# Start-up rework: conditioning row broadcast by PE, layernorm statistics on GpSimd, per-chunk `wk` loads with a chunk-major first K projection, and early x tiles staged in unused `h1` space

A Trainium2 kernel in raw Bass for eight cores, reviewed for correctness before it was run.

## The reference

~~~python
import numpy as np
import jax
import jax.numpy as jnp
def _softmax(x, axis=-1):
    return jax.nn.softmax(x, axis=axis)
def _gelu(x):
    return jax.nn.gelu(x, approximate=True)
def _silu(x):
    return jax.nn.silu(x)
def _sigmoid(x):
    return jax.nn.sigmoid(x)
def _layernorm(x, axis=-1, eps=1e-5):
    m = jnp.mean(x, axis=axis, keepdims=True)
    v = jnp.var(x, axis=axis, keepdims=True)
    return (x - m) / jnp.sqrt(v + eps)
def _scatter_add(tgt, idx, src, axis=0):
    return tgt.at[idx].add(src)
def _segment_sum(src, seg, n):
    return jax.ops.segment_sum(src, seg, n)
kernel_name = 'mk_adaln_d1_jaxref_1024_ee6137'
def setup_inputs(seed: int = 0):
    np.random.seed(seed)
    _w = jnp.asarray
    def _L0_attn_setup():
        import math
        import jax, jax.numpy as jnp
        import numpy as np
        EMB = 1024
        HEADS = 16
        HEAD_DIM = EMB // HEADS
        def _srms_norm(x, eps=1e-12):
            dtype = x.dtype
            xf = x.astype(jnp.float32)
            scale = 1.0 / math.sqrt(x.shape[-1])
            n = jnp.linalg.norm(xf * scale, axis=-1, keepdims=True)
            return (xf / jnp.maximum(n, eps)).astype(dtype)
        key = jax.random.key(seed)
        ks = jax.random.split(key, 6)
        b, l = (4, 4096)
        x = jax.random.normal(ks[0], (b, l, EMB), dtype=jnp.float32)
        std = math.sqrt(2.0 / (EMB + EMB))
        Wq = jax.random.normal(ks[1], (EMB, EMB), dtype=jnp.float32) * std
        Wk = jax.random.normal(ks[2], (EMB, EMB), dtype=jnp.float32) * std
        Wv = jax.random.normal(ks[3], (EMB, EMB), dtype=jnp.float32) * std
        Wu = jax.random.normal(ks[4], (EMB, EMB), dtype=jnp.float32) * std
        Wo = jax.random.normal(ks[5], (EMB, EMB), dtype=jnp.float32) * std
        return {'x': x, 'Wq': Wq, 'Wk': Wk, 'Wv': Wv, 'Wu': Wu, 'Wo': Wo}
    _L0_attn_in = _L0_attn_setup()
    def _L0_ffn_setup():
        import jax, jax.numpy as jnp
        import numpy as np
        QMAX = 127.0
        EPS = 1e-08
        def _quantize_per_token(x):
            amax = jnp.clip(jnp.max(jnp.abs(x), axis=-1, keepdims=True), EPS, None)
            scale = amax / QMAX
            x_q = jnp.clip(jnp.round(x / scale), -128, 127)
            return (x_q, scale)
        def _quantize_per_channel(w):
            amax = jnp.clip(jnp.max(jnp.abs(w), axis=-1, keepdims=True), EPS, None)
            scale = amax / QMAX
            w_q = jnp.clip(jnp.round(w / scale), -128, 127)
            return (w_q, scale)
        key = jax.random.key(seed)
        k1, k2, k3 = jax.random.split(key, 3)
        B, S, DIN, DOUT = (8, 4096, 1024, 1024)
        x = jax.random.normal(k1, (B, S, DIN), dtype=jnp.float32)
        weight = jax.random.normal(k2, (DOUT, DIN), dtype=jnp.float32) * 0.02
        bias = jax.random.normal(k3, (DOUT,), dtype=jnp.float32)
        return {'x': x, 'weight': weight, 'bias': bias}
    _L0_ffn_in = _L0_ffn_setup()
    _L0_c = _w((lambda *s: np.random.randn(*s).astype(np.float32) * 0.05)(8, 1024))
    _L0_wmod = _w((lambda *s: np.random.randn(*s).astype(np.float32) * 0.05)(1024, 6 * 1024) * (1024 ** -0.5))
    _d = {
        "L0_attn_x": _L0_attn_in["x"],
        "L0_attn_Wq": _L0_attn_in["Wq"],
        "L0_attn_Wk": _L0_attn_in["Wk"],
        "L0_attn_Wv": _L0_attn_in["Wv"],
        "L0_attn_Wu": _L0_attn_in["Wu"],
        "L0_attn_Wo": _L0_attn_in["Wo"],
        "L0_ffn_weight": _L0_ffn_in["weight"],
        "L0_ffn_bias": _L0_ffn_in["bias"],
        "L0_c": _L0_c,
        "L0_wmod": _L0_wmod,
    }
    _x0 = _d["L0_attn_x"]
    _d["L0_attn_x"] = jax.random.normal(jax.random.fold_in(jax.random.key(seed), 1), (8, 2048, 1024), dtype=_x0.dtype)
    del _x0
    return _d
def reference(L0_attn_x, L0_attn_Wq, L0_attn_Wk, L0_attn_Wv, L0_attn_Wu, L0_attn_Wo, L0_ffn_weight, L0_ffn_bias, L0_c, L0_wmod):
    def _L0_attn_ref(x, Wq, Wk, Wv, Wu, Wo):
        import math
        import jax, jax.numpy as jnp
        import numpy as np
        EMB = 1024
        HEADS = 16
        HEAD_DIM = EMB // HEADS
        def _srms_norm(x, eps=1e-12):
            dtype = x.dtype
            xf = x.astype(jnp.float32)
            scale = 1.0 / math.sqrt(x.shape[-1])
            n = jnp.linalg.norm(xf * scale, axis=-1, keepdims=True)
            return (xf / jnp.maximum(n, eps)).astype(dtype)
        b, l, d = x.shape
        h, hd = (HEADS, HEAD_DIM)
        scale = math.sqrt(hd)
        def proj(W):
            return jnp.einsum('bld,ed->ble', x, W).reshape(b, l, h, hd).transpose(0, 2, 1, 3)
        q = jax.nn.relu(proj(Wq)) / scale
        k = jax.nn.relu(proj(Wk)) / scale
        v = proj(Wv)
        u = jax.nn.silu(proj(Wu))
        kv = jnp.einsum('bhlk,bhlv->bhkv', k, v)
        out = jnp.einsum('bhlk,bhkv->bhlv', q, kv)
        out = _srms_norm(out) * u
        out = out.transpose(0, 2, 1, 3).reshape(b, l, d)
        return jnp.einsum('bld,ed->ble', out, Wo)
    def _L0_ffn_ref(x, weight, bias):
        import jax, jax.numpy as jnp
        import numpy as np
        QMAX = 127.0
        EPS = 1e-08
        def _quantize_per_token(x):
            amax = jnp.clip(jnp.max(jnp.abs(x), axis=-1, keepdims=True), EPS, None)
            scale = amax / QMAX
            x_q = jnp.clip(jnp.round(x / scale), -128, 127)
            return (x_q, scale)
        def _quantize_per_channel(w):
            amax = jnp.clip(jnp.max(jnp.abs(w), axis=-1, keepdims=True), EPS, None)
            scale = amax / QMAX
            w_q = jnp.clip(jnp.round(w / scale), -128, 127)
            return (w_q, scale)
        B, S, DIN = x.shape
        w_q, w_scale = _quantize_per_channel(weight.astype(jnp.float32))
        x_flat = x.reshape(-1, DIN).astype(jnp.float32)
        x_q, x_scale = _quantize_per_token(x_flat)
        out = jnp.matmul(x_q, w_q.T) * x_scale * w_scale.T
        out = out.reshape(B, S, -1) + bias
        return out.astype(x.dtype)
    x = L0_attn_x
    mod = (_silu(L0_c) @ L0_wmod).reshape(L0_c.shape[0], 6, 1, -1)
    sa, ca, ga, sb, cb, gb = (mod[:, 0], mod[:, 1], mod[:, 2], mod[:, 3], mod[:, 4], mod[:, 5])
    ga = (2 * (ga >= 0) - 1) * jnp.maximum(jnp.abs(ga), 0.25)
    gb = (2 * (gb >= 0) - 1) * jnp.maximum(jnp.abs(gb), 0.25)
    h = _layernorm(x, axis=-1) * (1 + ca) + sa
    x = x + ga * _L0_attn_ref(h, L0_attn_Wq, L0_attn_Wk, L0_attn_Wv, L0_attn_Wu, L0_attn_Wo)
    h = _layernorm(x, axis=-1) * (1 + cb) + sb
    x = x + gb * _L0_ffn_ref(h, L0_ffn_weight, L0_ffn_bias)
    return x
~~~

## The kernel before

This version passed the check below.

~~~python
import math
import numpy as np
import concourse.bass as bass
import concourse.mybir as mybir
from concourse.bass_utils import run_bass_kernel_spmd
F32 = mybir.dt.float32
BF16 = mybir.dt.bfloat16
F16 = mybir.dt.float16
AF = mybir.ActivationFunctionType
ALU = mybir.AluOpType
AX = mybir.AxisListType.X
D = 1024
T = 2048
NT = 4
NG = 16
NC = 8
HALF = 1536.0
UP = 1024.0
XR = 5
SR = 3
class Queue:
    def __init__(self, nc, name):
        self.sem = nc.alloc_semaphore("s_" + name)
        self.items = []
        self.n = 0
    def do(self, fn, *after, inc=True):
        self.items.append(([t for t in after if t is not None], fn, self.sem if inc else None, 1))
        if inc:
            self.n += 1
        return (self.sem, self.n)
    def dma(self, slot, out, in_, *after, add=False):
        slot.n += 16
        how = {"accum_op": ALU.add} if add else {}
        self.items.append(([t for t in after if t is not None],
                           lambda e: e.dma_start(out=out, in_=in_, **how), slot.sem, 16))
        return (slot.sem, slot.n)
    def emit(self, eng):
        seen = {}
        for after, fn, sem, step in self.items:
            need = {}
            for s, v in after:
                if v > need.get(s.name, (s, 0))[1]:
                    need[s.name] = (s, v)
            for s, v in need.values():
                if v > seen.get(s.name, 0):
                    eng.wait_ge(s, v)
                    seen[s.name] = v
            if fn is None:
                continue
            ins = fn(eng)
            if sem is not None:
                ins.then_inc(sem, step)
class Slot:
    def __init__(self, nc, name):
        self.sem = nc.alloc_semaphore("d_" + name)
        self.n = 0
def build_nc():
    nc = bass.Bass("TRN2", target_bir_lowering=False,
                   detect_race_conditions=False)
    def dram(name, shape, dt=F32, kind="ExternalInput"):
        return nc.dram_tensor(name, shape, dt, kind=kind)
    d_x = dram("x_tm", [T, D])
    d_w = {w: dram(w, [128, 2, NC, 512]) for w in ("wk", "wv", "wq", "wu")}
    d_wo = dram("wo", [128, NC, D])
    d_fw = dram("ffn_w", [128, NC, D])
    d_fb = dram("ffn_b", [1, D])
    d_c = dram("c_col", [128, NC])
    d_cr = dram("c_row", [1, D])
    d_wa = dram("wmod_a", [128, NC, 2 * D])
    d_wb = dram("wmod_b", [128, 4, NC, D])
    d_idb = dram("ident_bf", [128, 128], BF16)
    d_idh = dram("ident_h", [128, 128], F16)
    d_blk = dram("blocks_bf", [128, 128], BF16)
    d_out = dram("out_tm", [T, D], kind="ExternalOutput")
    BASE, CAP = 17440, 229368
    size = {F32: 4, BF16: 2, F16: 2}
    cur = [BASE]
    def sb(name, shape, dt=F32, at=None):
        nbytes = int(np.prod(shape[1:])) * size[dt]
        off = cur[0] if at is None else at
        if at is None:
            cur[0] = off + ((nbytes + 31) // 32) * 32
        assert off + nbytes <= CAP, f"SBUF overflow: {name} {off + nbytes - CAP}"
        return nc.alloc_sbuf_tensor_at(name, list(shape), dt, offset=off)
    h1_at = cur[0]
    h1 = sb("h1", [128, NT, NC, 512], BF16)
    wk_at = cur[0]
    wk = sb("wk_s", [128, 2, NC, 512], BF16)
    wv_at = cur[0]
    wv = sb("wv_s", [128, 2, NC, 512], BF16)
    wq_at = cur[0]
    wq = sb("wq_s", [128, 2, NC, 512], BF16)
    wu = sb("wu_s", [128, 2, NC, 512], BF16)
    wo = sb("wo_s", [128, NC, D], BF16)
    stage_at = cur[0]
    stage = [sb(f"stage{j}", [128, 2048]) for j in range(SR)]
    accb = sb("accb", [128, D])
    big = sb("big", [128, 512])
    row_g = sb("row_g", [128, D])
    rows_at = cur[0]
    row_cb = sb("row_cb", [128, D])
    row_sb = sb("row_sb", [128, D])
    row_gbb = sb("row_gbb", [128, D])
    xr = [sb(f"xr{j}", [128, D]) for j in range(XR)]
    tmp_at = cur[0]
    xh = [sb(f"xh{j}", [128, D], BF16) for j in range(4)]
    kT = [sb(f"kT{j}", [128, D], BF16) for j in range(4)]
    vT = [sb(f"vT{j}", [128, D], BF16) for j in range(4)]
    tmp_end = cur[0]
    wa = [sb(f"wa{j}", [128, 2048], at=wq_at + 8192 * j) for j in range(NC)]
    silr = sb("silr", [128, D], at=rows_at)
    junk = sb("junk", [128, D], at=rows_at + 4096)
    kT1 = [sb(f"kT1{j}", [128, D], BF16, at=h1_at + 24576 + 2048 * j) for j in range(4)]
    id_b = sb("id_b", [128, 128], BF16)
    id_h = sb("id_h", [128, 128], F16)
    blk = sb("blk", [128, 128], BF16)
    on_f = sb("on_f", [128, 128])
    c_col = sb("c_s", [128, NC])
    silc = sb("silc", [128, NC])
    sa_c = sb("sa_c", [128, NC])
    ca_c = sb("ca_c", [128, NC])
    ca1 = sb("ca1", [128, NC])
    ws_c = sb("ws_c", [128, NC])
    wm_c = sb("wm_c", [128, NC])
    wr_c = sb("wr_c", [128, NC])
    cst = sb("cst", [128, 4])
    halfc, nhalf, mhalf, upc = (cst[:, j:j + 1] for j in range(4))
    bn6 = [sb(f"bn6_{j}", [128, 12]) for j in range(4)]
    mv = [sb(f"mv{j}", [128, 2]) for j in range(4)]
    rt = [sb(f"rt{j}", [128, 1]) for j in range(4)]
    nmr = [sb(f"nmr{j}", [128, 1]) for j in range(4)]
    b6 = [sb(f"b6_{j}", [128, 12]) for j in range(2)]
    m2 = [sb(f"m2_{j}", [128, 2]) for j in range(2)]
    s2 = [sb(f"s2_{j}", [128, 2]) for j in range(2)]
    sq = [sb(f"sq_{j}", [128, 1]) for j in range(2)]
    nm = [sb(f"nm_{j}", [128, 1]) for j in range(2)]
    ve = [sb(f"ve{j}", [128, 1]) for j in range(2)]
    r2 = [sb(f"r2_{j}", [128, 1]) for j in range(2)]
    am = [sb(f"am{j}", [128, 1]) for j in range(2)]
    xs = [sb(f"xs{j}", [128, 1]) for j in range(4)]
    rs = [sb(f"rs{j}", [128, 1]) for j in range(2)]
    kv_bd = sb("kv_bd", [128, NC, 128], BF16)
    fq = sb("fq", [128, NC, D], BF16, at=wk_at)
    q_s = sb("q_s", [128, NC, 512], BF16, at=wv_at)
    u_s = [sb("u_s0", [128, NC, 512], BF16, at=wv_at + 8192),
           sb("u_s1", [128, NC, 512], BF16, at=tmp_at + 8192)]
    wi = [sb(f"wi{j}", [128, D], F16, at=tmp_at + 2048 * j) for j in range(8)]
    xq = [sb(f"xq{j}", [128, D], F16, at=stage_at + 16384 + 2048 * j) for j in range(2)]
    xqT = [sb(f"xqT{j}", [128, NC, 128], BF16, at=stage_at + 20480 + 2048 * j) for j in range(2)]
    osq = [sb(f"osq{j}", [128, 512], BF16, at=tmp_at + 16384 + 1024 * j) for j in range(2)]
    rn = [sb(f"rn{j}", [128, 512], F32, at=tmp_at + 18432 + 2048 * j) for j in range(2)]
    scr = sb("scr", [128, D], BF16, at=tmp_at + 22528)
    assert tmp_at + 24576 <= tmp_end
    h2 = [sb(f"h2_{j}", [128, D], F32, at=stage_at + 4096 * j) for j in range(4)]
    pb = [nc.alloc_psum_tensor(f"pb{i}", [128, 512], F32) for i in range(8)]
    def bank16(i, dt=BF16):
        return pb[i][:].bitcast(dt)
    PE, DVE, ACT, POOL, SP = (Queue(nc, n) for n in ("pe", "dve", "act", "pool", "sp"))
    sl_x = {POOL: [Slot(nc, f"x{j}") for j in range(XR)],
            SP: [Slot(nc, f"xb{j}") for j in range(XR)]}
    sl_f = [Slot(nc, f"fill{j}") for j in range(NT)]
    sl_o = [Slot(nc, f"o{j}") for j in range(XR)]
    sl_y = [Slot(nc, f"y{j}") for j in range(4)]
    sl_s = [Slot(nc, f"st{j}") for j in range(SR)]
    sl_a = [Slot(nc, f"a{j}") for j in range(NC)]
    sl_w = {(w, hf): Slot(nc, f"{w}{hf}") for w in ("wk", "wv", "wq", "wu") for hf in range(2)}
    sl_c = Slot(nc, "const")
    sl_k = Slot(nc, "const2")
    sl_r = Slot(nc, "crow")
    sl_b = Slot(nc, "bias")
    x_tok = {}
    x_free = {}
    def load_x(q, key, g, after):
        s = key % XR
        x_tok[key] = q.dma(sl_x[q][s], xr[s][:],
                           bass.AP(d_x, g * 128 * D, [[D, 128], [1, D]]), *after)
    w_tok = {}
    def load_w(w, dst, hf, *after):
        w_tok[w, hf] = POOL.dma(sl_w[w, hf], dst[:, hf],
                                bass.AP(d_w[w], hf * NC * 512,
                                        [[2 * NC * 512, 128], [512, NC], [1, 512]]), *after)
    st_n = [0]
    st_tok = {}
    st_free = {}
    wa_free = {}
    def load_stage(src, off, row, *after):
        n = st_n[0]
        st_n[0] += 1
        st_tok[n] = SP.dma(sl_s[n % SR], stage[n % SR][:],
                           bass.AP(src, off, [[row, 128], [1, 2048]]),
                           st_free.get(n - SR), wa_free[NC - 1], *after)
        return n
    t_c = SP.dma(sl_c, c_col[:], d_c.ap())
    t_cr = SP.dma(sl_r, silr[:], bass.AP(d_cr, 0, [[0, 128], [1, D]]))
    SP.dma(sl_k, id_b[:], d_idb.ap())
    SP.dma(sl_k, id_h[:], d_idh.ap())
    t_const = SP.dma(sl_k, blk[:], d_blk.ap())
    wa_tok = [SP.dma(sl_a[dc], wa[dc][:],
                     bass.AP(d_wa, dc * 2 * D, [[NC * 2 * D, 128], [1, 2048]])) for dc in range(NC)]
    t_ones = DVE.do(lambda e: e.memset(on_f[:], 1.0))
    t_half = DVE.do(lambda e: e.memset(halfc, HALF))
    t_half = DVE.do(lambda e: e.memset(nhalf, -HALF))
    t_up = DVE.do(lambda e: e.memset(upc, math.log(UP)))
    t_mh = DVE.do(lambda e: e.memset(mhalf, -0.5))
    t_kvz = DVE.do(lambda e: e.memset(kv_bd[:], 0.0))
    t_silr = ACT.do(lambda e: e.activation(out=silr[:], in_=silr[:], func=AF.Silu), t_cr)
    t_silc = ACT.do(lambda e: e.activation(out=silc[:], in_=c_col[:], func=AF.Silu), t_c)
    for g in range(4):
        load_x(POOL, g, g, ())
    load_w("wk", wk, 0, wa_tok[4])
    load_w("wk", wk, 1)
    xh_tok = {}
    tp_tok = {}
    ev_tok = {}
    t_mod_a = [None]
    def xhat(g):
        i, j = divmod(g, 4)
        x = xr[g % XR]
        for hf in range(2):
            t = DVE.do(lambda e, hf=hf: e.bn_stats(
                out=bn6[j][:, 6 * hf:6 * hf + 6], in_=x[:, 512 * hf:512 * hf + 512]), x_tok[g])
        t = DVE.do(lambda e: e.bn_aggr(out=mv[j][:], in_=bn6[j][:]), t)
        t = DVE.do(lambda e: e.tensor_scalar_add(out=rt[j][:], in0=mv[j][:, 1:2], scalar1=1e-5),
                   t, xh_tok.get(g - 4))
        t = DVE.do(lambda e: e.reciprocal(out=rt[j][:], in_=rt[j][:]), t)
        t = ACT.do(lambda e: e.activation(out=rt[j][:], in_=rt[j][:], func=AF.Sqrt), t)
        t = DVE.do(lambda e: e.scalar_tensor_tensor(out=nmr[j][:], in0=mv[j][:, 0:1], scalar=-1.0,
                                                    in1=rt[j][:], op0=ALU.mult, op1=ALU.mult), t)
        xh_tok[g] = x_free[g] = ACT.do(lambda e: e.activation(
            out=xh[j][:], in_=x[:], func=AF.Identity, scale=rt[j][:, 0:1], bias=nmr[j][:, 0:1]),
            t, tp_tok.get((i - 1, 3)))
    def transp(i, c):
        bank = bank16(2 + c % 2)
        for d in range(2):
            dc = 2 * c + d
            for j in range(4):
                tp = PE.do(lambda e, d=d, dc=dc, j=j: e.transpose(
                    out=bank[:, 512 * d + 128 * j:512 * d + 128 * j + 128],
                    in_=xh[j][:, 128 * dc:128 * dc + 128], identity=id_b[:]),
                    xh_tok[4 * i + j], t_const,
                    ev_tok.get((i, 2 * c - 3)) if c >= 2 else ev_tok.get((i - 1, 2 * c + 5)),
                    inc=(d == 1 and j == 3))
        tp_tok[i, c] = tp
        if i == 0:
            t = ACT.do(lambda e: e.copy(
                out=h1[:, i, 2 * c:2 * c + 2],
                in_=bank.rearrange("p (c o) -> p c o", c=2)), tp)
            ev_tok[i, 2 * c] = ev_tok[i, 2 * c + 1] = t
            return
        for d in range(2):
            dc = 2 * c + d
            ev_tok[i, dc] = ACT.do(lambda e, d=d, dc=dc: e.activation(
                out=h1[:, i, dc], in_=bank[:, 512 * d:512 * d + 512], func=AF.Identity,
                scale=ca1[:, dc:dc + 1], bias=sa_c[:, dc:dc + 1]), tp, t_mod_a[0],
                kv_tok.get((1, 3)) if i == 3 else None)
    ring = {"banks": [4, 5, 6], "n": 0, "free": {}}
    def take():
        b = ring["banks"][ring["n"] % len(ring["banks"])]
        ring["n"] += 1
        return b, ring["free"].get(b)
    def mm8(lhs, rhs, bank, *after, each=None):
        for dc in range(NC):
            t = PE.do(lambda e, dc=dc: e.matmul(pb[bank][:], lhs(dc), rhs(dc),
                                                start=(dc == 0), stop=(dc == NC - 1)),
                      *after, each(dc) if each else None, inc=(dc == NC - 1))
        return t
    k_tok, v_tok, kv_tok = {}, {}, {}
    kp_tok, vp_tok = {}, {}
    def kbuf(i, j):
        return kT1[j] if i == 1 else kT[j]
    def kproj(i, hf, j):
        b, free = take()
        t = kp_tok[i] = mm8(lambda dc: h1[:, i, dc, 128 * j:128 * j + 128], lambda dc: wk[:, hf, dc],
                            b, free, w_tok["wk", hf], each=lambda dc: ev_tok[i, dc])
        k_tok[i, j] = ring["free"][b] = ACT.do(lambda e: e.activation(
            out=kbuf(i, j)[:, 512 * hf:512 * hf + 512], in_=pb[b][:], func=AF.Relu, scale=0.125),
            t, kv_tok.get((0 if i == 2 else i - 1, j)) if i != 1 else None)
    def vproj(i, hf, j):
        b, free = take()
        t = vp_tok[i] = mm8(lambda dc: h1[:, i, dc, 128 * j:128 * j + 128], lambda dc: wv[:, hf, dc],
                            b, free, w_tok["wv", hf])
        v_tok[i, j] = ring["free"][b] = ACT.do(lambda e: e.copy(
            out=vT[j][:, 512 * hf:512 * hf + 512], in_=pb[b][:]), t, kv_tok.get((i - 1, j)))
    def kvprod(i, j):
        for p in range(NC):
            t = PE.do(lambda e, p=p: e.matmul(
                pb[p // 4][:, 128 * (p % 4):128 * (p % 4) + 128],
                kbuf(i, j)[:, 128 * p:128 * p + 128], vT[j][:, 128 * p:128 * p + 128],
                start=(i == 0 and j == 0 and p % 4 == 0),
                stop=(i == NT - 1 and j == 3 and p % 4 == 3)),
                k_tok[i, j], v_tok[i, j], inc=(p == NC - 1))
        kv_tok[i, j] = t
    b7 = [None]
    row_tok = {}
    t_acc = [None]
    acc_free = [None]
    big_free = [None]
    fold_tok = [None]
    t_gate = [None]
    def mod_piece(v, c):
        n = load_stage(d_wb, (v * NC + 2 * c) * D, 4 * NC * D, t_gate[0])
        s = stage[n % SR]
        for d in range(2):
            dc = 2 * c + d
            if dc == 0:
                t = DVE.do(lambda e, d=d: e.tensor_scalar(
                    out=accb[:], in0=s[:, 1024 * d:1024 * d + 1024], scalar1=silc[:, 0:1],
                    scalar2=None, op0=ALU.mult), st_tok[n], acc_free[0])
            else:
                t = DVE.do(lambda e, d=d, dc=dc: e.scalar_tensor_tensor(
                    out=accb[:], in0=s[:, 1024 * d:1024 * d + 1024], scalar=silc[:, dc:dc + 1],
                    in1=accb[:], op0=ALU.mult, op1=ALU.add), st_tok[n], t_acc[0])
            t_acc[0] = t
        st_free[n] = t
    def mod_row(v, hf):
        sl = slice(512 * hf, 512 * hf + 512)
        t = PE.do(lambda e: e.matmul(pb[7][:], on_f[:], accb[:, sl], start=True, stop=True),
                  t_acc[0], t_ones, b7[0])
        acc_free[0] = t
        if v == 1:
            t = DVE.do(lambda e: e.tensor_copy(out=row_sb[:, sl], in_=pb[7][:]), t)
        elif v == 2:
            t = DVE.do(lambda e: e.tensor_scalar_add(out=row_cb[:, sl], in0=pb[7][:], scalar1=1.0), t)
        else:
            dst = row_g[:, sl]
            t1 = DVE.do(lambda e: e.tensor_scalar(out=dst, in0=pb[7][:], scalar1=0.0, scalar2=2.0,
                                                  op0=ALU.is_ge, op1=ALU.mult), t, fold_tok[0])
            t2 = DVE.do(lambda e: e.scalar_tensor_tensor(out=big[:], in0=dst, scalar=1.0, in1=pb[7][:],
                                                         op0=ALU.subtract, op1=ALU.mult),
                        t1, big_free[0])
            t1 = DVE.do(lambda e: e.tensor_scalar_max(out=big[:], in0=big[:], scalar1=0.25), t2)
            t = DVE.do(lambda e: e.scalar_tensor_tensor(out=dst, in0=dst, scalar=1.0, in1=big[:],
                                                        op0=ALU.subtract, op1=ALU.mult), t1)
            b7[0] = t2
            row_tok[v, hf] = t
            big_free[0] = t
            return
        b7[0] = t
        row_tok[v, hf] = t
    def wo_piece(c):
        n = load_stage(d_wo, 2 * c * D, NC * D)
        s = stage[n % SR]
        for d in range(2):
            t = DVE.do(lambda e, d=d: e.tensor_tensor(
                out=wo[:, 2 * c + d], in0=s[:, 1024 * d:1024 * d + 1024], in1=row_g[:], op=ALU.mult),
                st_tok[n], row_tok[0, 0], row_tok[0, 1])
        st_free[n] = t
        fold_tok[0] = t
    fw_n, fw_tok, wi_free, fq_tok = {}, {}, {}, {}
    def ffn_quant(ec):
        c, d = divmod(ec, 2)
        if d == 0:
            fw_n[c] = load_stage(d_fw, 2 * c * D, NC * D)
        n = fw_n[c]
        w = stage[n % SR][:, 1024 * d:1024 * d + 1024]
        t = DVE.do(lambda e: e.tensor_reduce(
            out=wm_c[:, ec:ec + 1], in_=w, axis=AX, op=ALU.max, apply_absolute_value=True), st_tok[n])
        t = DVE.do(lambda e: e.tensor_scalar(
            out=ws_c[:, ec:ec + 1], in0=wm_c[:, ec:ec + 1], scalar1=1e-8, scalar2=1.0 / 127.0,
            op0=ALU.max, op1=ALU.mult), t)
        t = DVE.do(lambda e: e.reciprocal(out=wr_c[:, ec:ec + 1], in_=ws_c[:, ec:ec + 1]), t)
        fw_tok[ec] = DVE.do(lambda e: e.tensor_scalar(
            out=wi[ec][:], in0=w, scalar1=wr_c[:, ec:ec + 1], scalar2=HALF,
            op0=ALU.mult, op1=ALU.add), t, tp_tok[NT - 1, 3],
            kv_tok[NT - 1, 3] if ec > 3 else None)
        if d:
            st_free[n] = fw_tok[ec]
    def ffn_transp(ec):
        bank = bank16(7, F16)
        for ic in range(NC):
            tp = PE.do(lambda e, ic=ic: e.transpose(
                out=bank[:, 128 * ic:128 * ic + 128], in_=wi[ec][:, 128 * ic:128 * ic + 128],
                identity=id_h[:]), fw_tok[ec], b7[0], t_const, inc=(ic == NC - 1))
        wi_free[ec] = tp
        b7[0] = fq_tok[ec] = ACT.do(lambda e: e.activation(
            out=fq[:, :, 128 * ec:128 * ec + 128],
            in_=bank.rearrange("p (c o) -> p c o", c=NC), func=AF.Identity, bias=nhalf),
            tp, t_half, kp_tok[NT - 1])
    def wa_sum(dc):
        t = None
        for col, k in ((ca_c, 0), (sa_c, 1)):
            t = DVE.do(lambda e, col=col, k=k: e.scalar_tensor_tensor(
                out=junk[:], in0=wa[dc][:, D * k:D * k + D], scalar=1.0, in1=silr[:],
                op0=ALU.mult, op1=ALU.mult, accum_out=col[:, dc:dc + 1]), wa_tok[dc], t_silr, t,
                wa_free.get(dc - 1))
        wa_free[dc] = t
        t_mod_a[0] = DVE.do(lambda e: e.tensor_scalar_add(
            out=ca1[:, dc:dc + 1], in0=ca_c[:, dc:dc + 1], scalar1=1.0), t)
    def scale(dc):
        ev_tok[0, dc] = DVE.do(lambda e: e.tensor_scalar(
            out=h1[:, 0, dc], in0=h1[:, 0, dc], scalar1=ca1[:, dc:dc + 1], scalar2=sa_c[:, dc:dc + 1],
            op0=ALU.mult, op1=ALU.add), ev_tok[0, dc], t_mod_a[0])
    for dc in range(4):
        wa_sum(dc)
        xhat(dc)
    for c in range(4):
        transp(0, c)
    for dc in range(4, NC):
        wa_sum(dc)
        if dc == 5:
            for d in range(5):
                scale(d)
        if dc > 5:
            scale(dc - 1)
    scale(NC - 1)
    for g in range(4, 9):
        load_x(POOL, g, g, (x_free.get(g - XR),))
    load_w("wv", wv, 0)
    t_gate[0] = w_tok["wv", 0]
    mods = []
    for v in (0, 1, 2, 3):
        for c in range(4):
            mods.append(lambda v=v, c=c: mod_piece(v, c))
        if v == 3:
            mods.append(lambda: None)
        mods.append(lambda v=v: [mod_row(v, hf) for hf in range(2)])
        if v == 0:
            for c in range(4):
                mods.append(lambda c=c: wo_piece(c))
    def more_x(g, *weights):
        load_x(POOL, g, g, (x_free[g - XR],))
        for w, dst, hf in weights:
            load_w(w, dst, hf, wa_free[NC - 1])
    eight = [(hf, j) for hf in range(2) for j in range(4)]
    for n, (hf, j) in enumerate(eight):
        kproj(0, hf, j)
        if n >= 4:
            xhat(n)
    for g in (9, 10):
        more_x(g)
    load_w("wv", wv, 1)
    more_x(11)
    for c in range(4):
        transp(1, c)
    for n, (hf, j) in enumerate(eight):
        kproj(1, hf, j)
    for n, (hf, j) in enumerate(eight):
        vproj(0, hf, j)
        if n < 4:
            xhat(8 + n)
            if n == 0:
                more_x(12, ("wu", wu, 0), ("wu", wu, 1))
        if n >= 5:
            kvprod(0, n - 5)
        if n % 2:
            mods.pop(0)()
    for n, (hf, j) in enumerate(eight):
        vproj(1, hf, j)
        if n == 0:
            kvprod(0, 3)
        if n >= 5:
            kvprod(1, n - 5)
        if n < 4:
            transp(2, n)
        if n % 2:
            mods.pop(0)()
    for n, (hf, j) in enumerate(eight):
        kproj(2, hf, j)
        if n == 0:
            kvprod(1, 3)
        if n < 4:
            if n:
                more_x(12 + n, *([("wq", wq, n - 1)] if n < 3 else []))
            xhat(12 + n)
        if n % 2:
            mods.pop(0)()
    for n, (hf, j) in enumerate(eight):
        vproj(2, hf, j)
        if n >= 5:
            kvprod(2, n - 5)
        if n < 4:
            transp(3, n)
        if n % 2:
            mods.pop(0)()
    for n, (hf, j) in enumerate(eight):
        kproj(3, hf, j)
        if n == 0:
            kvprod(2, 3)
        if n % 2:
            mods.pop(0)()
    fquant = [lambda ec=ec: ffn_quant(ec) for ec in range(NC)]
    for n, (hf, j) in enumerate(eight):
        vproj(3, hf, j)
        if n >= 5:
            kvprod(3, n - 5)
        if mods:
            mods.pop(0)()
    u_tok, q_tok, ou_tok, o_tok = {}, {}, {}, {}
    w_done, f_done = {}, {}
    o_free, s_free = {}, {}
    osq_tok, ln_tok, rn_tok, ot_tok, s_tok = {}, {}, {}, {}, {}
    t_kv = [None]
    x_t, u_bank = {}, {}
    def qproj(i, ec):
        b, free = take()
        t = mm8(lambda dc: wq[:, ec // 4, dc, 128 * (ec % 4):128 * (ec % 4) + 128],
                lambda dc: h1[:, i, dc], b, free, w_tok["wq", ec // 4])
        if i == 0:
            q_tok[i, ec] = ring["free"][b] = DVE.do(lambda e: e.tensor_scalar(
                out=q_s[:, ec], in0=pb[b][:], scalar1=0.0, scalar2=0.125, op0=ALU.max, op1=ALU.mult),
                t, vp_tok[NT - 1])
            return
        q_tok[i, ec] = ring["free"][b] = ACT.do(lambda e: e.activation(
            out=q_s[:, ec], in_=pb[b][:], func=AF.Relu, scale=0.125), t, vp_tok[NT - 1],
            ou_tok.get((i - 1, ec)))
    def uproj(i, ec):
        b, free = take()
        t = mm8(lambda dc: wu[:, ec // 4, dc, 128 * (ec % 4):128 * (ec % 4) + 128],
                lambda dc: h1[:, i, dc], b, free, w_tok["wu", ec // 4])
        u_bank[i, ec] = b, t
    def usilu(i, ec):
        b, t = u_bank[i, ec]
        u_tok[i, ec] = ring["free"][b] = ACT.do(lambda e: e.activation(
            out=u_s[i % 2][:, ec], in_=pb[b][:], func=AF.Silu), t, vp_tok[NT - 1], kv_tok[NT - 1, 3],
            w_done.get(4 * (i - 2) + 3), wi_free[NC - 1] if i else None)
        ou_tok[i, ec] = DVE.do(lambda e: e.tensor_tensor(
            out=u_s[i % 2][:, ec], in0=q_s[:, ec], in1=u_s[i % 2][:, ec], op=ALU.mult),
            ot_tok[8 * i + ec], u_tok[i, ec])
    def ohead(i, p):
        b = p % 2
        n = 8 * i + p
        o_tok[i, p] = PE.do(lambda e: e.matmul(pb[b][:], kv_bd[:, p], q_s[:, p], start=True, stop=True),
                            q_tok[i, p], t_kv[0], o_free.get(b))
        osq_tok[n] = ACT.do(lambda e: e.activation(out=osq[n % 2][:], in_=pb[b][:], func=AF.Square,
                                                   scale=UP),
                            o_tok[i, p], s_tok.get(n - 2), kv_tok[NT - 1, 3])
    def shead(i, p):
        b = p % 2
        n = 8 * i + p
        s_tok[n] = PE.do(lambda e: e.matmul(pb[2][:], blk[:], osq[n % 2][:], start=True, stop=True),
                         osq_tok[n], ln_tok.get(n - 1), t_const, ev_tok[NT - 1, 7])
        ln_tok[n] = t = ACT.do(lambda e: e.activation(
            out=rn[n % 2][:], in_=pb[2][:], func=AF.Ln, scale=1.0 / 64.0),
            s_tok[n], ot_tok.get(n - 2))
        rn_tok[n] = ACT.do(lambda e: e.activation(
            out=rn[n % 2][:], in_=rn[n % 2][:], func=AF.Exp, scale=-0.5, bias=upc), t, t_up)
        ot_tok[n] = o_free[b] = DVE.do(lambda e: e.scalar_tensor_tensor(
            out=q_s[:, p], in0=rn[n % 2][:], scalar=1e12, in1=pb[b][:],
            op0=ALU.min, op1=ALU.mult), rn_tok[n], o_tok[i, p])
    def last_head(i):
        shead(i, 7)
        usilu(i, 0)
    def xunit(i, n):
        if n < 8:
            qproj(i, n)
            if n > 1:
                shead(i, n - 2)
            if n:
                ohead(i, n - 1)
        else:
            uproj(i, n - 8)
            if n == 8:
                shead(i, 6)
                ohead(i, 7)
                if i == 0:
                    last_head(0)
            else:
                usilu(i, n - 8)
    xq_tok, xqT_tok, y_tok, t_tok = {}, {}, {}, {}
    h_tok, hb_tok, r_tok, am_tok, x_p, sq_tok = {}, {}, {}, {}, {}, {}
    acts = {}
    def wproj(g, hf, act=False):
        i, j = divmod(g, 4)
        x = xr[(NG + g) % XR]
        a = g % 2
        acts[g] = act
        b, free = take()
        t = mm8(lambda dc: u_s[i % 2][:, dc, 128 * j:128 * j + 128],
                lambda dc: wo[:, dc, 512 * hf:512 * hf + 512], b, free, ou_tok[i, 7], fold_tok[0])
        w_done[g] = t
        sl = slice(512 * hf, 512 * hf + 512)
        if act:
            x_t[g, hf] = ring["free"][b] = DVE.do(lambda e: e.scalar_tensor_tensor(
                out=x[:, sl], in0=pb[b][:], scalar=1.0, in1=x[:, sl], op0=ALU.mult, op1=ALU.add,
                accum_out=s2[a][:, hf:hf + 1]), t, x_tok[NG + g])
        else:
            x_t[g, hf] = ring["free"][b] = DVE.do(lambda e: e.tensor_tensor(
                out=x[:, sl], in0=pb[b][:], in1=x[:, sl], op=ALU.add), t, x_tok[NG + g])
    def norm1(g):
        x = xr[(NG + g) % XR]
        a = g % 2
        if acts[g]:
            t = DVE.do(lambda e: e.tensor_scalar(
                out=nm[a][:], in0=s2[a][:, 0:1], scalar1=s2[a][:, 1:2], scalar2=-1.0 / D,
                op0=ALU.add, op1=ALU.mult), x_t[g, 0], x_t[g, 1])
            sq_tok[g] = ACT.do(lambda e: e.activation(
                out=scr[:], in_=x[:], func=AF.Square, bias=nm[a][:, 0:1], accum_out=sq[a][:]),
                t, kv_tok[NT - 1, 3])
            tv, var, k = sq_tok[g], sq[a], 1.0 / D
            mean, op = nm[a], ALU.add
        else:
            for hf in range(2):
                t = DVE.do(lambda e, hf=hf: e.bn_stats(out=b6[a][:, 6 * hf:6 * hf + 6],
                                                      in_=x[:, 512 * hf:512 * hf + 512]), x_t[g, hf])
            t = DVE.do(lambda e: e.bn_aggr(out=m2[a][:], in_=b6[a][:]), t)
            tv, var, k = t, m2[a][:, 1:2], 1.0
            mean, op = m2[a], ALU.subtract
        tv = POOL.do(lambda e: e.tensor_scalar(out=ve[a][:], in0=var[:, 0:1], scalar1=k, scalar2=1e-5,
                                               op0=ALU.mult, op1=ALU.add), tv)
        r_tok[g] = POOL.do(lambda e: e.tensor_tensor(out=r2[a][:], in0=ve[a][:], in1=mhalf,
                                                     op=ALU.pow), tv, t_mh, hb_tok.get(g - 2))
        h_tok[g] = DVE.do(lambda e: e.scalar_tensor_tensor(
            out=h2[g % 4][:], in0=x[:], scalar=mean[:, 0:1], in1=row_cb[:], op0=op, op1=ALU.mult),
            row_tok[2, 1], y_out.get(g - 4), t, fw_tok[7])
    def norm2(g):
        a = g % 2
        h = h2[g % 4]
        t = hb_tok[g] = DVE.do(lambda e: e.scalar_tensor_tensor(
            out=h[:], in0=h[:], scalar=r2[a][:, 0:1], in1=row_sb[:],
            op0=ALU.mult, op1=ALU.add), h_tok[g], r_tok[g], row_tok[1, 1])
        t = DVE.do(lambda e: e.tensor_reduce(out=am[a][:], in_=h[:], axis=AX, op=ALU.max,
                                             apply_absolute_value=True), t)
        t = DVE.do(lambda e: e.tensor_scalar(out=xs[g % 4][:], in0=am[a][:], scalar1=1e-8,
                                             scalar2=1.0 / 127.0, op0=ALU.max, op1=ALU.mult),
                   t, y_tok.get(g - 4))
        am_tok[g] = DVE.do(lambda e: e.reciprocal(out=rs[a][:], in_=xs[g % 4][:]),
                           t, xq_tok.get(g - 2))
    def quant(g):
        a = g % 2
        xq_tok[g] = ACT.do(lambda e: e.activation(
            out=xq[a][:], in_=h2[g % 4][:], func=AF.Identity, scale=rs[a][:, 0:1], bias=halfc),
            am_tok[g], t_half, t_tok.get(g - 2), fw_tok[NC - 1])
    def tquant(g):
        a = g % 2
        bank = bank16(7, F16)
        for ic in range(NC):
            tp = PE.do(lambda e, ic=ic: e.transpose(
                out=bank[:, 128 * ic:128 * ic + 128], in_=xq[a][:, 128 * ic:128 * ic + 128],
                identity=id_h[:]), xq_tok[g], b7[0], inc=(ic == NC - 1))
        t_tok[g] = tp
        b7[0] = xqT_tok[g] = ACT.do(lambda e: e.activation(
            out=xqT[a][:], in_=bank.rearrange("p (c o) -> p c o", c=NC), func=AF.Identity,
            bias=nhalf), tp, f_done.get(g - 2), fw_tok[NC - 1])
    def fproj(g, hf):
        key = NG + g
        x = xr[key % XR]
        a = g % 2
        b, free = take()
        sl = slice(512 * hf, 512 * hf + 512)
        t = mm8(lambda ic: xqT[a][:, ic], lambda ic: fq[:, ic, sl], b, free, xqT_tok[g], fq_tok[7])
        f_done[g] = t
        y_tok[g] = ring["free"][b] = DVE.do(lambda e: e.scalar_tensor_tensor(
            out=h2[g % 4][:, sl], in0=pb[b][:], scalar=xs[g % 4][:, 0:1], in1=row_g[:, sl],
            op0=ALU.mult, op1=ALU.mult), t, row_tok["gws"])
        if hf:
            y_out[g] = POOL.dma(sl_y[g % 4], out_rows(g), h2[g % 4][:], y_tok[g], x_out[g], add=True)
    y_out, x_out, fill_tok = {}, {}, {}
    def out_rows(g):
        return bass.AP(d_out, g * 128 * D, [[D, 128], [1, D]])
    def fill():
        for i in range(NT):
            fill_tok[i] = SP.dma(sl_f[i], bass.AP(d_out, i * 512 * D, [[D, 128], [128 * D, 4], [1, D]]),
                                 bass.AP(row_gbb, 0, [[D, 128], [0, 4], [1, D]]), row_tok["gbb"])
    def residual(g):
        key = NG + g
        x_out[g] = POOL.dma(sl_o[key % XR], out_rows(g), xr[key % XR][:], x_t[g, 0], x_t[g, 1],
                            fill_tok[g // 4], add=True)
        if g + XR < NG:
            load_x(SP, key + XR, g + XR, (x_out[g], h_tok[g], sq_tok.get(g)))
    kvprod(NT - 1, 3)
    for b in range(2):
        for s in range(2):
            src = bass.AP(pb[b], 64 * s * 512 + 64 * s, [[512, 64], [128, 4], [1, 64]])
            t_kv[0] = DVE.do(lambda e, b=b, s=s, src=src: e.tensor_copy(
                out=kv_bd[64 * s:64 * s + 64, 4 * b:4 * b + 4, 64 * s:64 * s + 64], in_=src),
                kv_tok[NT - 1, 3], t_kvz)
    o_free[0] = o_free[1] = t_kv[0]
    ring["banks"] = [4, 5, 6, 3]
    ring["n"] = 0
    ring["free"][3] = ev_tok[NT - 1, 7]
    for g in range(XR):
        load_x(SP, NG + g, g, (x_free.get(NG + g - XR),))
    t_bias = SP.dma(sl_b, row_gbb[:], bass.AP(d_fb, 0, [[0, 128], [1, D]]))
    def last_rows():
        row_tok["gbb"] = DVE.do(lambda e: e.tensor_tensor(out=row_gbb[:], in0=row_gbb[:], in1=row_g[:],
                                                          op=ALU.mult), t_bias, row_tok[3, 0], row_tok[3, 1])
        for ec in range(NC):
            t = DVE.do(lambda e, ec=ec: e.tensor_scalar(
                out=accb[:, 128 * ec:128 * ec + 128], in0=id_b[:], scalar1=ws_c[:, ec:ec + 1],
                scalar2=None, op0=ALU.mult), t_const, acc_free[0], fw_tok[ec])
        t_dg[0] = t
    t_dg = [None]
    def last_row():
        t = t_dg[0]
        for hf in range(2):
            sl = slice(512 * hf, 512 * hf + 512)
            tm = PE.do(lambda e, sl=sl: e.matmul(pb[7][:], on_f[:], accb[:, sl], start=True, stop=True),
                       t, b7[0])
            b7[0] = row_tok["gws"] = DVE.do(lambda e, sl=sl: e.tensor_tensor(
                out=row_g[:, sl], in0=pb[7][:], in1=row_g[:, sl], op=ALU.mult), tm, row_tok["gbb"])
    for n in range(16):
        xunit(0, n)
        if mods:
            mods.pop(0)()
        if fquant and n > 5:
            fquant.pop(0)()
        if n > 7:
            ffn_transp(n - 8)
    last_rows()
    fill()
    for g in range(NG):
        i, j = divmod(g, 4)
        act = j >= 2 or i == NT - 1
        X = [lambda n=n: xunit(i + 1, n) for n in range(4 * j, 4 * j + 4)] if i + 1 < NT else []
        if g > 1:
            tquant(g - 2)
        if X:
            X[0]()
        wproj(g, 0, act)
        if X and j == 2:
            last_head(i + 1)
        wproj(g, 1, act)
        norm1(g)
        if X:
            X[1]()
        if g > 1:
            fproj(g - 2, 0)
        norm2(g)
        if X:
            X[2]()
        if g > 1:
            fproj(g - 2, 1)
        quant(g)
        residual(g)
        if X:
            X[3]()
        if g == 0:
            last_row()
    for g in (NG - 2, NG - 1):
        tquant(g)
        fproj(g, 0)
        fproj(g, 1)
    SP.do(None, *[y_out[g] for g in range(NG)], inc=False)
    with nc.Block() as block:
        @block.sync
        def _(eng):
            SP.emit(eng)
        @block.gpsimd
        def _(eng):
            POOL.emit(eng)
        @block.vector
        def _(eng):
            DVE.emit(eng)
        @block.scalar
        def _(eng):
            ACT.emit(eng)
        @block.tensor
        def _(eng):
            PE.emit(eng)
    return nc
def _layout(w):
    return np.ascontiguousarray(w.T.reshape(8, 128, 2, 512).transpose(1, 2, 0, 3))
def kernel(L0_attn_x, L0_attn_Wq, L0_attn_Wk, L0_attn_Wv, L0_attn_Wu,
           L0_attn_Wo, L0_ffn_weight, L0_ffn_bias, L0_c, L0_wmod):
    import ml_dtypes
    bf = ml_dtypes.bfloat16
    x = np.ascontiguousarray(np.asarray(L0_attn_x, dtype=np.float32))
    wmod = np.asarray(L0_wmod, np.float32).reshape(8, 128, 6, 1024)
    shared = {
        "wq": _layout(np.asarray(L0_attn_Wq, np.float32)),
        "wk": _layout(np.asarray(L0_attn_Wk, np.float32)),
        "wv": _layout(np.asarray(L0_attn_Wv, np.float32)),
        "wu": _layout(np.asarray(L0_attn_Wu, np.float32)),
        "wo": np.ascontiguousarray(
            np.asarray(L0_attn_Wo, np.float32).T.reshape(8, 128, 1024).transpose(1, 0, 2)),
        "ffn_w": np.ascontiguousarray(
            np.asarray(L0_ffn_weight, np.float32).reshape(8, 128, 1024).transpose(1, 0, 2)),
        "ffn_b": np.ascontiguousarray(np.asarray(L0_ffn_bias, np.float32).reshape(1, 1024)),
        "wmod_a": np.ascontiguousarray(
            wmod.reshape(1024, 6, 8, 128)[:, [1, 0]].transpose(3, 2, 1, 0)).reshape(128, 8, 2048),
        "wmod_b": np.ascontiguousarray(wmod[:, :, [2, 3, 4, 5]].transpose(1, 2, 0, 3)),
        "ident_bf": np.eye(128).astype(bf),
        "ident_h": np.eye(128).astype(np.float16),
        "blocks_bf": np.kron(np.eye(2), np.ones((64, 64))).astype(bf),
    }
    carr = np.asarray(L0_c, np.float32)
    in_maps = []
    for b in range(8):
        m = dict(shared)
        m["x_tm"] = np.ascontiguousarray(x[b])
        m["c_row"] = np.ascontiguousarray(carr[b:b + 1])
        m["c_col"] = np.ascontiguousarray(carr[b].reshape(8, 128).T)
        in_maps.append(m)
    nc = build_nc()
    res = run_bass_kernel_spmd(nc, in_maps, core_ids=list(range(8)))
    return np.stack([np.asarray(res.results[b]["out_tm"]) for b in range(8)])
~~~

## The change

The change shortens the start of the kernel. The conditioning row is loaded once and broadcast by a one-row matmul. The inverse standard deviation moves to GpSimd as add, `pow` and multiply, and x tiles 5 to 7 are prefetched into the parts of `h1` not yet in use. `wk` arrives in eight chunks so that six K-projection groups can advance together, one chunk at a time, over six PSUM banks. Half of the second tile's evacuations move from ScalarE to VectorE.

~~~diff
--- before.py
+++ after.py
@@ -109,9 +109,11 @@
     tmp_end = cur[0]
     wa = [sb(f"wa{j}", [128, 2048], at=wq_at + 8192 * j) for j in range(NC)]
     silr = sb("silr", [128, D], at=rows_at)
     junk = sb("junk", [128, D], at=rows_at + 4096)
+    xe = {g: sb(f"xe{g}", [128, D], at=h1_at + 16384 + 4096 * (g - 5)) for g in (5, 6, 7)}
     kT1 = [sb(f"kT1{j}", [128, D], BF16, at=h1_at + 24576 + 2048 * j) for j in range(4)]
+    c_row = sb("c_row", [1, D], at=tmp_at)
     id_b = sb("id_b", [128, 128], BF16)
     id_h = sb("id_h", [128, 128], F16)
     blk = sb("blk", [128, 128], BF16)
     on_f = sb("on_f", [128, 128])
@@ -162,20 +164,32 @@
     sl_o = [Slot(nc, f"o{j}") for j in range(XR)]
     sl_y = [Slot(nc, f"y{j}") for j in range(4)]
     sl_s = [Slot(nc, f"st{j}") for j in range(SR)]
     sl_a = [Slot(nc, f"a{j}") for j in range(NC)]
-    sl_w = {(w, hf): Slot(nc, f"{w}{hf}") for w in ("wk", "wv", "wq", "wu") for hf in range(2)}
+    sl_w = {(w, hf): Slot(nc, f"{w}{hf}") for w in ("wv", "wq", "wu") for hf in range(2)}
+    sl_e = {g: Slot(nc, f"xe{g}") for g in (5, 6, 7)}
+    sl_k8 = [Slot(nc, f"wk{dc}") for dc in range(NC)]
     sl_c = Slot(nc, "const")
     sl_k = Slot(nc, "const2")
     sl_r = Slot(nc, "crow")
     sl_b = Slot(nc, "bias")
     x_tok = {}
     x_free = {}
+    def xbuf(g):
+        return xe[g] if g in xe else xr[g % XR]
+    def x_prev(g):
+        return g - 2 * XR if g - XR in xe else g - XR
     def load_x(q, key, g, after):
         s = key % XR
+        if key in xe:
+            x_tok[key] = q.dma(sl_e[key], xe[key][:], bass.AP(d_x, g * 128 * D, [[D, 128], [1, D]]), *after)
+            return
         x_tok[key] = q.dma(sl_x[q][s], xr[s][:],
                            bass.AP(d_x, g * 128 * D, [[D, 128], [1, D]]), *after)
     w_tok = {}
+    def load_wk(dc):
+        w_tok["wk", dc] = POOL.dma(sl_k8[dc], wk[:, :, dc],
+                                   bass.AP(d_w["wk"], dc * 512, [[2 * NC * 512, 128], [NC * 512, 2], [1, 512]]))
     def load_w(w, dst, hf, *after):
         w_tok[w, hf] = POOL.dma(sl_w[w, hf], dst[:, hf],
                                 bass.AP(d_w[w], hf * NC * 512,
                                         [[2 * NC * 512, 128], [512, NC], [1, 512]]), *after)
@@ -190,9 +204,9 @@
                            bass.AP(src, off, [[row, 128], [1, 2048]]),
                            st_free.get(n - SR), wa_free[NC - 1], *after)
         return n
     t_c = SP.dma(sl_c, c_col[:], d_c.ap())
-    t_cr = SP.dma(sl_r, silr[:], bass.AP(d_cr, 0, [[0, 128], [1, D]]))
+    t_cr = SP.dma(sl_r, c_row[:], d_cr.ap())
     SP.dma(sl_k, id_b[:], d_idb.ap())
     SP.dma(sl_k, id_h[:], d_idh.ap())
     t_const = SP.dma(sl_k, blk[:], d_blk.ap())
     wa_tok = [SP.dma(sl_a[dc], wa[dc][:],
@@ -202,34 +216,41 @@
     t_half = DVE.do(lambda e: e.memset(nhalf, -HALF))
     t_up = DVE.do(lambda e: e.memset(upc, math.log(UP)))
     t_mh = DVE.do(lambda e: e.memset(mhalf, -0.5))
     t_kvz = DVE.do(lambda e: e.memset(kv_bd[:], 0.0))
-    t_silr = ACT.do(lambda e: e.activation(out=silr[:], in_=silr[:], func=AF.Silu), t_cr)
+    for hf in range(2):
+        t = PE.do(lambda e, hf=hf: e.matmul(pb[4 + hf][:], on_f[0:1, :], c_row[:, 512 * hf:512 * hf + 512],
+                                            start=True, stop=True), t_cr, t_ones)
+        t_silr = ACT.do(lambda e, hf=hf: e.activation(out=silr[:, 512 * hf:512 * hf + 512], in_=pb[4 + hf][:],
+                                                      func=AF.Silu), t)
     t_silc = ACT.do(lambda e: e.activation(out=silc[:], in_=c_col[:], func=AF.Silu), t_c)
     for g in range(4):
         load_x(POOL, g, g, ())
-    load_w("wk", wk, 0, wa_tok[4])
-    load_w("wk", wk, 1)
+    for g in range(4, 8):
+        for dc in (2 * g - 8, 2 * g - 7):
+            load_wk(dc)
+        load_x(POOL, g, g, ())
     xh_tok = {}
     tp_tok = {}
     ev_tok = {}
     t_mod_a = [None]
+    nm_tok = {}
     def xhat(g):
         i, j = divmod(g, 4)
-        x = xr[g % XR]
+        x = xbuf(g)
         for hf in range(2):
             t = DVE.do(lambda e, hf=hf: e.bn_stats(
                 out=bn6[j][:, 6 * hf:6 * hf + 6], in_=x[:, 512 * hf:512 * hf + 512]), x_tok[g])
-        t = DVE.do(lambda e: e.bn_aggr(out=mv[j][:], in_=bn6[j][:]), t)
-        t = DVE.do(lambda e: e.tensor_scalar_add(out=rt[j][:], in0=mv[j][:, 1:2], scalar1=1e-5),
-                   t, xh_tok.get(g - 4))
-        t = DVE.do(lambda e: e.reciprocal(out=rt[j][:], in_=rt[j][:]), t)
-        t = ACT.do(lambda e: e.activation(out=rt[j][:], in_=rt[j][:], func=AF.Sqrt), t)
-        t = DVE.do(lambda e: e.scalar_tensor_tensor(out=nmr[j][:], in0=mv[j][:, 0:1], scalar=-1.0,
-                                                    in1=rt[j][:], op0=ALU.mult, op1=ALU.mult), t)
+        t = DVE.do(lambda e: e.bn_aggr(out=mv[j][:], in_=bn6[j][:]), t, nm_tok.get(g - 4))
+        t = POOL.do(lambda e: e.tensor_scalar(out=rt[j][:], in0=mv[j][:, 1:2], scalar1=1e-5, scalar2=None,
+                                              op0=ALU.add), t, xh_tok.get(g - 4))
+        t = POOL.do(lambda e: e.tensor_tensor(out=rt[j][:], in0=rt[j][:], in1=mhalf, op=ALU.pow), t, t_mh)
+        t = nm_tok[g] = POOL.do(lambda e: e.tensor_scalar(
+            out=nmr[j][:], in0=mv[j][:, 0:1], scalar1=rt[j][:, 0:1], scalar2=-1.0,
+            op0=ALU.mult, op1=ALU.mult), t)
         xh_tok[g] = x_free[g] = ACT.do(lambda e: e.activation(
             out=xh[j][:], in_=x[:], func=AF.Identity, scale=rt[j][:, 0:1], bias=nmr[j][:, 0:1]),
-            t, tp_tok.get((i - 1, 3)))
+            t, tp_tok.get((i - 1, 3)), t_silr if g < 2 else None)
     def transp(i, c):
         bank = bank16(2 + c % 2)
         for d in range(2):
             dc = 2 * c + d
@@ -248,8 +269,13 @@
             ev_tok[i, 2 * c] = ev_tok[i, 2 * c + 1] = t
             return
         for d in range(2):
             dc = 2 * c + d
+            if i == 1 and c % 2:
+                ev_tok[i, dc] = DVE.do(lambda e, d=d, dc=dc: e.tensor_scalar(
+                    out=h1[:, i, dc], in0=bank[:, 512 * d:512 * d + 512], scalar1=ca1[:, dc:dc + 1],
+                    scalar2=sa_c[:, dc:dc + 1], op0=ALU.mult, op1=ALU.add), tp, t_mod_a[0])
+                continue
             ev_tok[i, dc] = ACT.do(lambda e, d=d, dc=dc: e.activation(
                 out=h1[:, i, dc], in_=bank[:, 512 * d:512 * d + 512], func=AF.Identity,
                 scale=ca1[:, dc:dc + 1], bias=sa_c[:, dc:dc + 1]), tp, t_mod_a[0],
                 kv_tok.get((1, 3)) if i == 3 else None)
@@ -263,19 +289,36 @@
             t = PE.do(lambda e, dc=dc: e.matmul(pb[bank][:], lhs(dc), rhs(dc),
                                                 start=(dc == 0), stop=(dc == NC - 1)),
                       *after, each(dc) if each else None, inc=(dc == NC - 1))
         return t
+    b7 = [None]
     k_tok, v_tok, kv_tok = {}, {}, {}
     kp_tok, vp_tok = {}, {}
     def kbuf(i, j):
         return kT1[j] if i == 1 else kT[j]
     def kproj(i, hf, j):
         b, free = take()
         t = kp_tok[i] = mm8(lambda dc: h1[:, i, dc, 128 * j:128 * j + 128], lambda dc: wk[:, hf, dc],
-                            b, free, w_tok["wk", hf], each=lambda dc: ev_tok[i, dc])
+                            b, free, w_tok["wk", NC - 1], each=lambda dc: ev_tok[i, dc])
         k_tok[i, j] = ring["free"][b] = ACT.do(lambda e: e.activation(
             out=kbuf(i, j)[:, 512 * hf:512 * hf + 512], in_=pb[b][:], func=AF.Relu, scale=0.125),
             t, kv_tok.get((0 if i == 2 else i - 1, j)) if i != 1 else None)
+    k_free = {}
+    def k_first(units):
+        units = list(zip((4, 5, 6, 0, 1, 7), units))
+        last = {}
+        for dc in range(NC):
+            for b, (hf, j) in units:
+                last[b] = PE.do(lambda e, b=b, hf=hf, j=j, dc=dc: e.matmul(
+                    pb[b][:], h1[:, 0, dc, 128 * j:128 * j + 128], wk[:, hf, dc],
+                    start=(dc == 0), stop=(dc == NC - 1)),
+                    ev_tok[0, dc], w_tok["wk", dc], t_silr, inc=(dc == NC - 1))
+        for b, (hf, j) in units:
+            k_tok[0, j] = k_free[b] = ACT.do(lambda e, b=b, hf=hf, j=j: e.activation(
+                out=kT[j][:, 512 * hf:512 * hf + 512], in_=pb[b][:], func=AF.Relu, scale=0.125), last[b])
+        for b in ring["banks"]:
+            ring["free"][b] = k_free[b]
+        b7[0] = k_free[7]
     def vproj(i, hf, j):
         b, free = take()
         t = vp_tok[i] = mm8(lambda dc: h1[:, i, dc, 128 * j:128 * j + 128], lambda dc: wv[:, hf, dc],
                             b, free, w_tok["wv", hf])
@@ -287,11 +330,10 @@
                 pb[p // 4][:, 128 * (p % 4):128 * (p % 4) + 128],
                 kbuf(i, j)[:, 128 * p:128 * p + 128], vT[j][:, 128 * p:128 * p + 128],
                 start=(i == 0 and j == 0 and p % 4 == 0),
                 stop=(i == NT - 1 and j == 3 and p % 4 == 3)),
-                k_tok[i, j], v_tok[i, j], inc=(p == NC - 1))
+                k_tok[i, j], v_tok[i, j], k_free[0], k_free[1], inc=(p == NC - 1))
         kv_tok[i, j] = t
-    b7 = [None]
     row_tok = {}
     t_acc = [None]
     acc_free = [None]
     big_free = [None]
@@ -390,22 +432,23 @@
         ev_tok[0, dc] = DVE.do(lambda e: e.tensor_scalar(
             out=h1[:, 0, dc], in0=h1[:, 0, dc], scalar1=ca1[:, dc:dc + 1], scalar2=sa_c[:, dc:dc + 1],
             op0=ALU.mult, op1=ALU.add), ev_tok[0, dc], t_mod_a[0])
     for dc in range(4):
+        xhat(dc)
         wa_sum(dc)
-        xhat(dc)
     for c in range(4):
         transp(0, c)
+    for dc in range(3):
+        scale(dc)
     for dc in range(4, NC):
         wa_sum(dc)
+        scale(dc - 1)
         if dc == 5:
-            for d in range(5):
-                scale(d)
-        if dc > 5:
-            scale(dc - 1)
+            xhat(4)
     scale(NC - 1)
-    for g in range(4, 9):
-        load_x(POOL, g, g, (x_free.get(g - XR),))
+    for g in range(5, 8):
+        xhat(g)
+    load_x(POOL, 8, 8, (x_free[x_prev(8)],))
     load_w("wv", wv, 0)
     t_gate[0] = w_tok["wv", 0]
     mods = []
     for v in (0, 1, 2, 3):
@@ -417,16 +460,15 @@
         if v == 0:
             for c in range(4):
                 mods.append(lambda c=c: wo_piece(c))
     def more_x(g, *weights):
-        load_x(POOL, g, g, (x_free[g - XR],))
+        load_x(POOL, g, g, (x_free[x_prev(g)],))
         for w, dst, hf in weights:
             load_w(w, dst, hf, wa_free[NC - 1])
     eight = [(hf, j) for hf in range(2) for j in range(4)]
-    for n, (hf, j) in enumerate(eight):
+    k_first(eight[:6])
+    for hf, j in eight[6:]:
         kproj(0, hf, j)
-        if n >= 4:
-            xhat(n)
     for g in (9, 10):
         more_x(g)
     load_w("wv", wv, 1)
     more_x(11)
~~~

## The check

The check is the build for the chip, then a run in the instruction-level simulator with its race detector on. The run must end, and the outputs must be finite and agree with the reference within bounds. The ways it can end:

A. it passes
B. a data race: two accesses to the same memory (SBUF, PSUM or DRAM) that nothing orders, a PSUM bank conflict among them
C. a semaphore race: a wait that different increments can meet, or an increment or clear that is not ordered with a wait and can change what the wait sees
D. deadlock or hang: instructions wait on each other for ever, whether the build finds the cycle, the simulator stops, or the run times out
E. NaN or inf turns up in an output or on the way
F. wrong values: finite, but they differ from the reference by more than the check allows
G. a read of memory that was never written or still holds another tile's data, or an access out of bounds
H. the build refuses the kernel: no space, an operand or instruction that the hardware rules do not allow, or a check of the builder such as low-precision accumulation
I. the chip stops the program with an error

## The review, before the run

**Aliased SBUF, the highest risk.**
- `xe5` and `xe6` fill `h1[:,2]` (bytes 16384 to 24575). `xe7` covers 24576 to 28671, which is `kT1[0]`, `kT1[1]` and part of `h1[:,3]`.
- The readers of `xe7` are `bn_stats` on DVE and the Identity activation on ACT. The `kT1` writes in `kproj(1)` carry no token of their own.
- They are still ordered. `transp(1,c)` waits on `xh_tok[4 * i + j]`, its evacuation gives `ev_tok[1,dc]`, PE waits on that, and ACT waits on PE. The DVE read precedes through POOL's `nm_tok`.
- The same chain covers `h1[:,2]` in `transp(2)`.
- `c_row` lies over `xh[0]` and `xh[1]` on partition 0. `t_silr if g < 2` orders DMA, PE read, Silu, then the `xh` write. `xh[2]` starts at +4096, so it is clear.

**x ring.**
- `x_prev` gives 8→3, 9→4, 10→0, 11→1, 12→2, 13→8, 14→9, 15→10. Each is the last tenant of the same `xr` slot.
- Keys 16 to 20 follow 11 to 15, which also match.
- Each of these reloads waits on `x_free`, so slot counts stay unambiguous. The `xe` tiles have their own semaphores.

**GpSimd statistics.**
- `rt[j]` is rewritten only after `xh_tok.get(g - 4)`. `bn_aggr` rewrites `mv[j]` only after `nm_tok.get(g - 4)`.
- Each POOL step waits on the one before, and `t_mh` covers the `pow` operand.
- `pow` on POOL over a `[128,1]` operand was already used by `norm1`.
- The formula is unchanged: (var + 1e-5)^-0.5 and -mean·rstd.

**PSUM.**
- The broadcast uses banks 4 and 5. `k_first` waits on `t_silr` before writing them.
- `k_first` uses banks 4, 5, 6, 0, 1, 7: six groups, one per bank, so interleaved starts do not clear each other.
- The ring gets `k_free[4]`, `k_free[5]` and `k_free[6]`. `b7[0]` gets `k_free[7]`. `kvprod` waits on `k_free[0], k_free[1]`.
- Banks 0 and 1 now hold written bits before `kvprod`. Its start is set only at `p % 4 == 0`. The Trainium skill's PSUM page says a starting matmul clears the bits of the whole 2 KiB bank in the quadrants it writes. The other three column blocks therefore overwrite on their first pass.
- In `transp(1)`, DVE drains bank 3 and ACT drains bank 2. `ev_tok[1,3]` and `ev_tok[1,7]` guard reuse of bank 3.

**`wk` loads.**
- `kproj` waits only on `w_tok["wk", NC - 1]`. `k_first` precedes it on PE and has waited on all eight chunk tokens.
- The source pattern `[NC*512, 2], [1, 512]` at `dc * 512` matches `wk[:, :, dc]`. The fp32 to bf16 cast stays on the GpSimd queue, as the skill's DMA page requires.

**K coverage.** `k_first` handles six of the eight (hf, j) units, and two go through `kproj`. `k_tok[0,2]` and `k_tok[0,3]` end on the later ACT token.

**Queues.**
- POOL issues all first loads before any waiting compute. `load_x 8` then waits on ACT's `xh 3`, which depends only on earlier POOL work.
- DVE runs `scale(0..2)` after `wa_sum(3)`, when `t_mod_a` and the ACT copies exist. `scale(7)` follows `wa_sum(7)`.
- No cycle was found over PE, ACT, DVE, POOL and SP.

**Numerics.** Broadcasting with an fp32 row of ones reproduces `c`. The DVE evacuation computes the same multiply-add as ACT.

**Least trusted.** `sb("c_row", ...)` reuses the name of `dram("c_row", ...)`. Every other SBUF copy of an input has a distinct name (`wk_s`, `wo_s`, `c_s`). If the builder demands unique names across spaces, it refuses here; if lookup is by name, the input may land in the wrong tensor. No line in the code settles this. The GpSimd `tensor_scalar` with a pointer scalar is a smaller question.

Chances: A 62%, B 6%, C 1%, D 3%, E 3%, F 5%, G 4%, H 15%, I 1%.

Forecast: A.

## The result

The version passed the check. It also gave the right result on a Trainium2 chip.

## An earlier try

An earlier version of this change failed with a data race:

~~~text
PsumBankConflict: PSUM bank conflict (core 0): Activation READ(pb2) and the earlier DVE READ(pb2) both use PSUM bank 2, partitions 0-31, and nothing orders them: the earlier instruction is DVE instruction #63 and engine Activation is only synchronized with DVE instructions through #62. Two engines may not access one 2048-byte PSUM bank within the same 32-partition quadrant at the same time, reads included and whether or not their bytes overlap (here partitions 0-127 on DVE and 0-127 on Activation): the bank is one single-ported RAM per partition and the hardware does not arbitrate. On trn2 the NEFF runs to completion and NRT reports TRAINIUM_NC_ERROR_TYPE_PSUM_COLLISION (NRT_EXEC_COMPLETED_WITH_ERR, code 1004), a colliding read can return corrupted data and a colliding Activation or DVE write is mostly dropped; measured for every pairing of a PE write, an Activation read or write and a DVE read or write in one block, clean across quadrants and across banks. Order the two with a semaphore wait, or put them on different banks. (neuron-cc's scheduler fences such pairs, in a pass concourse does not run; Tile serializes the accesses to each PSUM bank.)
[cut]
~~~

From that version to this one:

~~~diff
--- before.py
+++ after.py
@@ -259,8 +259,7 @@
                     out=bank[:, 512 * d + 128 * j:512 * d + 128 * j + 128],
                     in_=xh[j][:, 128 * dc:128 * dc + 128], identity=id_b[:]),
                     xh_tok[4 * i + j], t_const,
-                    *([ev_tok.get((i, 2 * c - 3 - k)) for k in range(2)] if c >= 2 else
-                      [ev_tok.get((i - 1, 2 * c + 5 - k)) for k in range(2)]),
+                    ev_tok.get((i, 2 * c - 3)) if c >= 2 else ev_tok.get((i - 1, 2 * c + 5)),
                     inc=(d == 1 and j == 3))
         tp_tok[i, c] = tp
         if i == 0:
@@ -271,7 +270,7 @@
             return
         for d in range(2):
             dc = 2 * c + d
-            if i == 1 and d:
+            if i == 1 and c % 2:
                 ev_tok[i, dc] = DVE.do(lambda e, d=d, dc=dc: e.tensor_scalar(
                     out=h1[:, i, dc], in0=bank[:, 512 * d:512 * d + 512], scalar1=ca1[:, dc:dc + 1],
                     scalar2=sa_c[:, dc:dc + 1], op0=ALU.mult, op1=ALU.add), tp, t_mod_a[0])
~~~

## Why

The evacuation of `transp(1, c)` decides this case, because the earlier try failed there. Its test was `if i == 1 and d:`. One bank, `bank16(2 + c % 2)`, is 2 KiB per partition and holds both halves `512 * d` of a chunk. ACT drained half 0 and DVE drained half 1. Both waited on the same `tp`, and neither waited on the other.

The tool reported `Activation READ(pb2) and the earlier DVE READ(pb2)`, with nothing to order them. The earlier PE wait on two tokens did protect the next transposes into the bank, but it could not order two readers of one chunk. Disjoint columns do not help, as the message says.

This version tests `if i == 1 and c % 2:`. Odd `c` always means bank 3, so of the two transpose banks, the evacuations of `transp(1, c)` on DVE read only bank 3 and those on ACT only bank 2. A whole chunk is drained by one engine, so one token per chunk is enough.
- `c = 2` waits on `ev_tok[i, 1]` and `c = 3` on `ev_tok[i, 3]`.
- In the next trip, `c = 0` waits on `ev_tok[i-1, 5]` and `c = 1` on `ev_tok[i-1, 7]`.
- Each of these comes with or after the last drain of the bank's previous chunk. Within trip 0 it is the token of ACT's one copy of the chunk; for `i - 1 == 0` it is the token of `scale`, which itself waited for ACT's copy.
- In trip 2, ACT returns to bank 3 only behind a `tp` whose PE group waited for DVE's `ev_tok[1, 7]`.

**Six open K groups.** `k_first` keeps one group in each of banks 4, 5, 6, 0, 1 and 7, so no start clears another group's bits. Banks 4 and 5 first carried the broadcast, and the wait on `t_silr` covers ACT's reads of them. The next group on bank 4, in `kproj`, is held off by `ring["free"][b] = k_free[b]`. Without that line PE could write the bank while ACT read it (not run). The waits on `k_free[0], k_free[1]` in `kvprod` add nothing for the first product: `k_tok[0, 0]` is already bank 1's ACT token, which comes after bank 0's.

**Chunked `wk`.** `kproj` names only `w_tok["wk", NC - 1]`. The Trainium skill's page on DMA says that DMAs need not complete in issue order. Naming only the last token is sound because PE has already waited on `w_tok["wk", dc]` for all eight chunks in `k_first`, each on its own semaphore.

**Borrowed space.** `xe[5]` and `xe[6]` fill `h1[:, 2]`. `xe[7]` covers `kT1[0]` and `kT1[1]`. The `kT1` writes of trip 1 carry only the PE token, but that PE group waits on `ev_tok[1, dc]`, which follows transposes that waited on `xh_tok[7]`. `c_row` lies under `xh[0]` and `xh[1]`, and `t_silr if g < 2` orders it.

**Statistics on POOL.** `mv[j]` now has a reader on another engine than its writer. `nm_tok.get(g - 4)` on `bn_aggr` states directly the order that `bn_aggr`'s wait on the `bn_stats` token used to give. In this issue order another path already gives it for `xhat(4)`: DVE runs `scale(0)` first, which waits for ACT's copy, and that copy follows PE transposes that waited on `xh_tok[0]` to `xh_tok[3]`. Dropping the token was not run.

The runs do not settle which of these waits is strictly needed, since only one slip was run. It also does not show any gain in speed.

## On a chip

A simulator pass leaves open whether the chip's own arithmetic, such as `pow` on GpSimd in place of the ScalarE square root, stays within the bounds. The reported chip run closes that for this kernel and these inputs; this rests on that run and the code, and nothing shown measures the error or the time.

## The review in hindsight

The forecast of A was right. The deciding step was "In `transp(1)`, DVE drains bank 3 and ACT drains bank 2", with `ev_tok[1,3]` and `ev_tok[1,7]` named as guards for reuse. The split by bank is exactly the property the earlier try lacked. The tracing of `xe7` under `kT1` also holds.

The ranking of risk was weaker. The review put its least trust in the shared name `c_row` and gave H 15%. No line showed that names must differ between DRAM and SBUF, and the build took it. The bank split got two sentences and no account of why a split by `d` would collide, though both halves index one `bank`.

One step is loose: "which depends only on earlier POOL work" is said of `xh 3`, which also needs DVE's `bn_aggr` and ACT's queue. The conclusion survives, because those items come earlier in their own queues.

## What to carry to other kernels

When evacuation of PSUM is shared between two engines, divide it by bank and not by columns inside a bank: two engines' reads of one bank and quadrant can collide when nothing orders them. A wait that holds PE back from reusing the bank does not order its two readers. When a small step moves to another engine, check each buffer it reads or writes, since a wait on the old engine's own tokens no longer covers the step and some wait, direct or through other engines, must replace it.
